# A change to a kernel

A Trainium2 kernel in raw Bass. Each change is traced through the code before it is run; then its result is given, and at the end why.

## The inputs

From the reference program:

~~~python
kernel_name = 'mk_seq_postln_d1_jaxref_r8_d602ba'
_drawn_inputs = setup_inputs
def setup_inputs(seed: int=0):
    np.random.seed(seed)
    _w = jnp.asarray
    def _L0_attn_setup():
        import jax, jax.numpy as jnp
        import numpy as np
        DIM = 128
        N_HEADS = 16
        B, T = (2, 256)
        key = jax.random.key(seed)
        ks = jax.random.split(key, 9)
        s = 1.0 / np.sqrt(DIM)
        return {'x': jax.random.normal(ks[0], (B, T, DIM), dtype=jnp.float32), 'Wq': jax.random.normal(ks[1], (DIM, DIM), dtype=jnp.float32) * s, 'bq': jnp.zeros((DIM,), dtype=jnp.float32), 'Wk': jax.random.normal(ks[2], (DIM, DIM), dtype=jnp.float32) * s, 'bk': jnp.zeros((DIM,), dtype=jnp.float32), 'Wv': jax.random.normal(ks[3], (DIM, DIM), dtype=jnp.float32) * s, 'bv': jnp.zeros((DIM,), dtype=jnp.float32), 'Wo': jax.random.normal(ks[4], (DIM, DIM), dtype=jnp.float32) * s, 'bo': jnp.zeros((DIM,), dtype=jnp.float32)}
    _L0_attn_in = _L0_attn_setup()
    def _L0_ffn_setup():
        import jax, jax.numpy as jnp
        import numpy as np
        B, S, D, E, F = (2, 128, 128, 14, 256)
        key = jax.random.key(seed)
        k0, k1, k2, k3 = jax.random.split(key, 4)
        h = jax.random.normal(k0, (B, S, D), jnp.float32)
        gate_w = jax.random.normal(k1, (E, D), jnp.float32) * 0.02
        w1 = jax.random.normal(k2, (E, D, F), jnp.float32) * (1.0 / np.sqrt(D).astype(np.float32))
        b1 = jnp.zeros((E, F), jnp.float32)
        w2 = jax.random.normal(k3, (E, F, D), jnp.float32) * (1.0 / np.sqrt(F).astype(np.float32))
        b2 = jnp.zeros((E, D), jnp.float32)
        return {'h': h, 'gate_w': gate_w, 'w1': w1, 'b1': b1, 'w2': w2, 'b2': b2}
    _L0_ffn_in = _L0_ffn_setup()
    _d = {'L0_attn_x': _L0_attn_in['x'], 'L0_attn_Wq': _L0_attn_in['Wq'], 'L0_attn_bq': _L0_attn_in['bq'], 'L0_attn_Wk': _L0_attn_in['Wk'], 'L0_attn_bk': _L0_attn_in['bk'], 'L0_attn_Wv': _L0_attn_in['Wv'], 'L0_attn_bv': _L0_attn_in['bv'], 'L0_attn_Wo': _L0_attn_in['Wo'], 'L0_attn_bo': _L0_attn_in['bo'], 'L0_ffn_gate_w': _L0_ffn_in['gate_w'], 'L0_ffn_w1': _L0_ffn_in['w1'], 'L0_ffn_b1': _L0_ffn_in['b1'], 'L0_ffn_w2': _L0_ffn_in['w2'], 'L0_ffn_b2': _L0_ffn_in['b2']}
    _x0 = _d['L0_attn_x']
    _d['L0_attn_x'] = jax.random.normal(jax.random.fold_in(jax.random.key(seed), 1), (8, 512, 128), dtype=_x0.dtype)
    del _x0
    return _d
def setup_inputs(seed=0):
    import zlib
    import numpy as np
    out = dict(_drawn_inputs(seed))
    spreads = {'L0_attn_bq': (0.0, 0.63),
     'L0_attn_bk': (0.0, 0.8),
     'L0_attn_bv': (0.0, 0.1),
     'L0_attn_bo': (0.0, 0.1),
     'L0_ffn_b1': (0.0, 0.348),
     'L0_ffn_b2': (0.0, 0.1)}
    factors = {}
    for name, (base, spread) in spreads.items():
        noise = np.random.default_rng([zlib.crc32(name.encode()), seed]).standard_normal(out[name].shape)
        drawn = base * np.exp(spread * noise) if base else spread * noise
        out[name] = jnp.asarray(drawn.astype(out[name].dtype))
    for name, factor in factors.items():
        out[name] = (out[name] * factor).astype(out[name].dtype)
    return out
~~~

## The kernel

This version passes the check below. Parts that the changes do not touch are left out, as marked.

~~~python
from contextlib import ExitStack
import concourse.bass as bass
from concourse import mybir
ALU = mybir.AluOpType
ACT = mybir.ActivationFunctionType
AX = mybir.AxisListType
F32 = mybir.dt.float32
F32R = mybir.dt.float32r
BF16 = mybir.dt.bfloat16
I32 = mybir.dt.int32
def post_ln_attention_moe(nc, x, xT, WqT, bq, WkT, bk, WvT, bv, WoT, bo, gateT, w1, b1T, w2, b2, out):
    B, T, D = x.shape
    P = 128
    H = 16
    HD = D // H
    NQ = T // P
    NG = H // 4
    E, _, F = w1.shape
    FC = F // P
    NTOK = B * T
    TILES = NTOK // P
    TOPK = 2
    REG = NTOK + P
    ROW = D + 4
    DUMP = E * REG
    STEP = 16
    LAG = 2
    LOOK = 4
    WR = 4
    B1_AT, W2_AT, B2_AT, WCOLS = F, F + FC, 2 * F + FC, 2 * F + FC + D
# ... lines 31 to 36 stand in the diff
    NBANK = 10
    NUNIT = 5
    EB = NQ * E
    with ExitStack() as ctx:
        def sb(name, shape, dt=F32):
            return ctx.enter_context(nc.sbuf_tensor(name, shape, dt))
        def sem(name):
            return ctx.enter_context(nc.semaphore(name))
        dq = nc.dram_tensor("dq", [H, HD, 8, T], BF16).ap()
        dk = nc.dram_tensor("dk", [2, H, HD, 8, T], BF16).ap()
        xs_dram = nc.dram_tensor("xs_dram", [DUMP + P, ROW], F32).ap()
        o_dram = nc.dram_tensor("o_dram", [TOPK * NTOK, D], F32).ap()
        ident = sb("ident", [P, P])
# ... lines 50 to 55 left out
        DG = D + E
# ... lines 57 to 64 left out
        experts = sb("experts", [P, E, WCOLS])
# ... lines 66 to 68 left out
        part = {n: sb(n, [P, T], BF16) for n in ("q_1", "q_2", "q_3", "k_1", "k_2", "k_3")}
# ... lines 70 to 91 left out
        x1s = [[sb(f"x1_{parity}_{choice}", [P, NQ, ROW]) for choice in ("first", "second")]
               for parity in ("even", "odd")]
# ... lines 94 to 101 left out
        top = sb("top", [P, 4, NQ])
# ... lines 103 to 105 left out
        nxt = sb("nxt", [P, E])
        reg0 = sb("reg0", [P, E])
        posf = sb("posf", [P, TOPK, NQ])
        pos = sb("pos", [P, 2, TOPK, NQ], I32)
        slot = sb("slot", [P, TOPK, NQ])
# ... lines 111 to 121 stand in the diff
        xsT = sb("xsT", [P, 2, P])
        w_cur = sb("w_cur", [P, WR, WCOLS])
        hT_sb = sb("hT_sb", [P, 2, F])
        y_sb = probs[:, 0, 0, 0:STEP * D].rearrange("p (n d) -> p n d", d=D)
        diag = probs[:].rearrange("p u h t -> p (u h t)")[:, STEP * D:(STEP + B * TOPK * NQ) * D].rearrange(
# ... lines 127 to 134 left out
        psum = ctx.enter_context(nc.psum_tensor("psum", [P, 8, T], F32))
        ps_s = psum[:, 0:4, :].rearrange("p (s k) t -> p s k t", s=2)
        ps_t = psum[:, 4:6, :]
        ps_o = psum[:, 6, :]
        ps_m = psum[:, 7, :]
        S = {n: sem(n) for n in """
# ... lines 141 to 143 left out
            q_parts k_parts q_left k_left q_stored k_stored m_high m_split
            m_rows st_filled exp_done s_filled s_reduced masked
            pv_filled rz_ready o_ready
# ... lines 147 to 153 stand in the diff
            """.split()}
        ITEMS = ("m", "ot", "q", "k", "va", "vb", "on", "woa", "wob", "rk")
        filled = {n: sem(n + "_filled") for n in ITEMS}
        drained = {n: sem(n + "_drained") for n in ITEMS}
        xs_loaded = [sem(f"xs_loaded_{r}") for r in range(STEP)]
        scattered = [sem(f"scattered_{parity}") for parity in ("even", "odd")]
        y_scattered = [sem(f"y_scattered_{r}") for r in range(STEP)]
# ... lines 161 to 163 left out
        MISC = {
# ... lines 165 to 183 left out
        NTOP = 13
        LAST = {
            "misc": {**{at: item for at, item in MISC.items() if item != "rk"}, (3, 1): "rk"},
            "shared": {**{at: item for at, item in SHARED_AT.items() if item != "rk"}, (3, 2): "rk"},
            "top": {(2, 2): (0, 1, 2, 3, 4, 5), (2, 6): (6,)},
            "rank": {(3, 2): (0, 1, 2)},
            "ln": {(2, 4): (0, 1), (2, 6): (2, 3)},
# ... lines 191 to 196 stand in the diff
        def closing(b):
            return isinstance(b, int) and b == B - 1
        def misc_of(b):
            return LAST["misc"] if closing(b) else MISC
# ... lines 201 to 208 left out
        ORDER = sorted(MISC)
# ... lines 210 to 221 left out
        def batches(eng, body):
            body(-1, 1)
            body(0, 0)
            body(1, 1)
            with eng.Fori(1, (B - 2) // 2) as i:
                body(2 * i, 0)
                body(2 * i + 1, 1)
# ... lines 229 to 262 stand in the diff
            h = g % 2
# ... lines 264 to 270 stand in the diff
            for row in rows:
                eng.dma_start(xs_dram[bass.ds(row, P), :], pad[:]).then_inc(S["padded"], 16)
        block = ctx.enter_context(nc.Block())
        @block.sync
        def _(sp):
            def hold(s, n):
                sp.wait_ge(s, n)
                if not isinstance(n, int):
                    sp.sem_inc(S["sp_turn"], 1)
# ... lines 280 to 327 left out
            def store_parts(b, name, odd):
                if name == "q" or not (isinstance(b, int) and b == 1):
                    for cc in range(NG):
# ... lines 331 to 336 stand in the diff
                    if live(nb):
                        if isinstance(nb, int) and nb == 0 and ncg == 0:
                            sp.wait_ge(S["scratch_set"], 16 * 5)
# ... lines 340 to 355 left out
                    if c == 1 and live(b) and live(b + 1):
                        hold(filled["vb"], b + 1)
                        sp.dma_start(xTv_sb[:], xT[bass.ds(b + 1, 1)].rearrange("b d t -> (b d) t")
                                     ).then_inc(S["xTv_loaded"], 16)
                    if c == 2 and live(b):
                        if not (isinstance(b, int) and b == 0):
# ... lines 362 to 367 stand in the diff
                                     x1s[1 - odd][0][:, :, 0:D]).then_inc(S["xr_copied"], 16)
            for n in (1, 2, 3):
# ... lines 370 to 386 stand in the diff
                u = q % FIN
                if q >= FIN:
                    sp.wait_ge(S["summed"], q - FIN + 1)
                sp.dma_start(fin_o[:, u, :, :, :].rearrange("p i k d -> p (i k d)"),
                             o_dram[q * T * TOPK:(q + 1) * T * TOPK, :].rearrange("(p r) d -> p (r d)", p=P)
                             ).then_inc(o_loaded[u], 16)
            def store_results(q):
                sp.wait_ge(S["fin_ready"], q + 1)
# ... lines 395 to 403 left out
        def _(pool):
# ... lines 405 to 450 left out
            def body(b, odd):
                for c in range(NG):
                    if live(b):
                        n = (b * NG + c) * NBANK
                        for p in range(2):
                            if c == 1 and p == 1 and live(b - 1):
                                reciprocal_spread(b - 1)
                            pr = probs[:, c % 2, p, :]
                            for upto, view in (
                                    (4, pr[:, 0:4 * T].rearrange("p (n t) -> p n t", t=T)[:, :, 0:P]),
                                    (4, pr[:, 2 * T:4 * T].rearrange("p (n t) -> p n t", t=T)[:, :, 3 * P:4 * P]),
                                    (5, pr[:, 4 * T:5 * T].rearrange("p (n t) -> p n t", t=2 * P)[:, :, 0:P])):
                                pool.wait_ge(S["exp_done"], n + 5 * p + upto)
                                turn()
                                pool.affine_select(out=view, in_=view, compare_op=ALU.is_ge, fill=0.0, base=0,
                                                   pattern=[[0, view.shape[1]], [1, P]], channel_multiplier=-1
                                                   ).then_inc(S["masked"], 1)
                            send_rows(b, c, p, odd)
                            if closing(b) and (c, p) == (3, 0):
                                send(b - 1, 1 - odd, range(LAST["early"]))
                            if c == 0 and p == 0 and live(b - 1):
                                add_bias(b - 1)
                    if c == 0 and not live(b) and live(b - 1):
                        add_bias(b - 1)
                        send(b - 2, odd, range(LAST["early"], TOPK * NQ))
                    if c == 1 and not live(b) and live(b - 1):
# ... lines 477 to 482 stand in the diff
                pool.wait_ge(S["x_loaded"], 16 * (b + 1))
                turn()
                if not (isinstance(b, int) and b == 0):
                    pool.wait_ge(drained["wob"], b)
# ... lines 487 to 489 left out
                pool.tensor_tensor(xbo[:], xb[:], bo_bc[:].unsqueeze(1).to_broadcast([P, NQ, D]),
                                   ALU.add).then_inc(S["xbo_ready"], 1)
# ... lines 492 to 508 left out
            def send(b, odd, these):
                if 0 in these:
                    pool.wait_ge(S["pos_ready"], b + 1)
                    turn()
                    pool.wait_ge(S["x1_ids"], TOPK * (b + 1))
# ... lines 514 to 516 left out
                for n in these:
                    k, i = n // NQ, n % NQ
                    turn()
# ... lines 520 to 532 stand in the diff
                    pool.wait_ge(S["clipped"], q + 1)
                    rows = xr[:, q * T:(q + 1) * T]
                    pool.tensor_tensor(rows, rows, fin[:, q % FIN, :], ALU.add).then_inc(S["residual_pool"], 1)
# ... lines 536 to 549 left out
        def _(act):
# ... lines 551 to 577 left out
            def body(b, odd):
                for c in range(NG):
                    for k in range(NBANK):
# ... lines 581 to 586 left out
                        if k == M_AT + 3 and live(owner(b, c, "m")[0]):
                            _, oc, n = owner(b, c, "m")
                            act.wait_ge(drained["m"], n + 1)
                            for row in range(2):
                                act.dma_start(qst[6 + row:P:64, oc, :, :].rearrange("h e (i q) -> h e i q", i=NQ),
                                              nmpart[16 * row:16 * row + 16, oc % 2, :]).then_inc(S["m_rows"], 16)
                        if live(b):
                            exp_bank(b, c, k)
                        ln_at = LAST["ln"] if closing(b) else LN_AT
                        if (c, k) in ln_at and live(b - 1):
                            layernorm_rows(b - 1, ln_at[c, k], 1 - odd)
                        if (c, k) == (LAST["copy"] if closing(b) else (3, 1)) and live(b - 1):
# ... lines 599 to 604 stand in the diff
                                    ob = owner(b, c, name)[0]
                                    if live(ob) and not (isinstance(ob, int) and ob == 0):
                                        take_part(ob, name, n, ps_m)
                        item = MISC.get((c, k - 1) if k else (c - 1, NBANK - 1))
                        if item is None or not live(owner(b, c, item)[0]):
                            continue
                        ob = owner(b, c, item)[0]
                        if item in ("va", "vb"):
                            first = 0 if item == "va" else 2
                            halves = ps_m[:, 0:2 * DG].rearrange("p (i w) -> p i w", i=2)
                            act.wait_ge(filled[item], ob + 1)
# ... lines 616 to 619 left out
                            act.activation(x_lg[:, odd, first:first + 2, :], halves[:, :, D:DG], ACT.Copy
                                           ).then_inc(drained[item], 1)
            act.dma_start(gate_sb[:], gateT).then_inc(S["gate_loaded"], 16)
# ... lines 623 to 633 stand in the diff
                    act.wait_ge(S["xsT_filled"], j + 1)
                    if j >= 2:
                        act.wait_ge(S["h_filled"], j - 1)
                    act.activation(xsT[:, u % 2, :], psum[:, u % 2, 0:P], ACT.Copy).then_inc(S["xsT_copied"], 1)
                j -= 1
                if tile_live(j):
                    u = j % STEP
                    act.wait_ge(S["h_filled"], j + 1)
                    if j >= 2:
                        act.wait_ge(S["y_filled"], j - 1)
                    for ch in range(FC):
# ... lines 645 to 656 stand in the diff
                    diagonal(j - DIAG_FROM)
            for q in range(B):
                act.wait_ge(S["fin_off"], q + 1)
                for n in range(NQ):
                    rows = xr[:, q * T + P * n:q * T + P * n + P]
                    last = act.activation(rows, rows, ACT.Identity, bias=fin_off[:, q % 2, n:n + 1],
                                          scale=fin_rs[:, q % 2, n:n + 1])
                last.then_inc(S["fin_ready"], 1)
        @block.tensor
        def _(pe):
# ... lines 667 to 727 left out
            def project(b, name, bank):
                if isinstance(b, int) and b == 0:
                    pe.wait_ge(S["const_loaded"], 64)
                pe.wait_ge(S["xT_loaded"], 16 * (b + 1))
                pe.matmul(bank, (wq_sb if name == "q" else wk_sb)[:], xT_sb[:], start=True, stop=True,
                          skip_group_check=True).then_inc(filled[name], 1)
            def take_off(b, name, n, bank):
                if isinstance(b, int) and b == 0:
                    pe.wait_ge(S["masks_ready"], 5)
                pe.wait_ge(S[name + "_parts"], 3 * b + n)
                pe.matmul(bank, nident[:], part[f"{name}_{n}"][:], start=False, stop=True, skip_group_check=True
                          ).then_inc(S[name + "_left"], 1)
            def shared(b, c, k, item, odd):
# ... lines 741 to 754 left out
                if item in ("va", "vb"):
                    if isinstance(ob, int) and ob == 0 and item == "va":
                        pe.wait_ge(S["weights_loaded"], 16 * 3)
                    pe.wait_ge(S["xTv_loaded"], 16 * (ob + 1))
                    for n in range(2):
# ... lines 760 to 765 stand in the diff
                        last = pe.matmul(halves[:, n, :], onT_sb[:, P * i:P * i + P], wo_sb[:], start=True, stop=True)
                if item == "rk":
                    pe.wait_ge(S["hot_ready"], ob + 1)
                    pe.matmul(ps_m[:, 0:EB], tri[:], hotb[:].rearrange("p i e -> p (i e)"), start=True, stop=False,
                              skip_group_check=True)
                    for i in range(NQ):
# ... lines 772 to 774 left out
                        last = pe.matmul(ps_m[:, EB:EB + E], ones[:], hotb[:, i, :], start=False, stop=(i == NQ - 1),
                                         skip_group_check=True)
                last.then_inc(filled[item], 1)
            def body(b, odd):
                for c in range(NG):
                    sb_, sc_ = ahead(b, c, 2)
                    pb_, pc_ = ahead(b, c, -1)
                    if isinstance(b, int) and b == -1 and c == 2:
                        pe.wait_ge(S["st_zeroed"], 2)
                        pe.wait_ge(S["idents_ready"], 2)
                        pe.wait_ge(S["masks_ready"], 8)
                        pe.wait_ge(S["const_ready"], 5)
                    for k in range(NBANK):
                        if live(b):
                            score_bank(b, c, k)
                        if k == M_AT and live(ahead(b, c, 1)[0]):
                            turn_maxima(*ahead(b, c, 1))
                        if k in UNIT_AT and live(sb_):
                            score_unit(sb_, sc_, UNIT_AT[k])
                        if k in PV_AT and live(pb_):
# ... lines 795 to 800 stand in the diff
                            for n in (1, 2):
                                if MISC.get((c, k - PART_STEP * n)) == name:
# ... lines 803 to 808 stand in the diff
                pe.matmul(psum[:, 3, 0:E], mean_w[:], gate_sb[:], start=True, stop=True).then_inc(S["gate_means"], 1)
            def fold(part):
                if part == 0:
                    pe.wait_ge(drained["vb"], 1)
                    pe.wait_ge(S["wo_loaded"], 16 * 9)
                    pe.transpose(ps_m[:, 0:P], wo_sb[:, 0:D], ident[:])
                    pe.transpose(ps_m[:, P:2 * P], bo_bc[:], ident[:]).then_inc(S["w_turned"], 1)
                if part == 1:
                    pe.wait_ge(S["w_turned_out"], 1)
                    pe.wait_ge(S["gate_centred"], 1)
                    for n in range(2):
                        last = pe.matmul(ps_m[:, E * n:E * n + E], turned_w[:, n, :], wv_sb[:, D:DG],
                                         start=True, stop=True)
                    last.then_inc(S["gate_folded"], 1)
                if part == 2:
                    pe.wait_ge(S["wo_gated"], 1)
# ... lines 825 to 848 stand in the diff
                    u = j % STEP
                    pe.wait_ge(S["xsT_copied"], j + 1)
                    pe.wait_ge(S["w_copied"], j + 1)
                    if j >= 2:
                        pe.wait_ge(S["gelu_done"], j - 1)
                    for ch in range(FC):
                        last = pe.matmul(psum[:, 2 + u % 2, P * ch:P * ch + P], w_cur[:, u % WR, P * ch:P * ch + P],
                                         xsT[:, u % 2, :], start=True, stop=True)
                    last.then_inc(S["h_filled"], 1)
                j -= 1
# ... lines 859 to 872 stand in the diff
            pe.wait_ge(S["gelu_done"], NT)
            for q in range(B):
                if q == 4:
                    pe.wait_ge(S["y_copied"], NT)
# ... lines 877 to 879 left out
            pe.wait_ge(S["diag_ready"], B * TOPK * NQ)
# ... lines 881 to 888 left out
        def _(dve):
            def linker(s, base):
                n = [0]
                def link(ins):
                    n[0] += 1
                    ins.then_inc(s, 1)
                    dve.wait_ge(s, base + n[0])
                return link
# ... lines 897 to 1002 left out
            def top_part(b, part):
# ... lines 1004 to 1019 left out
                if part == 2:
# ... lines 1021 to 1023 left out
                    dve.scalar_tensor_tensor(out=lg2[:], in0=hot[0][:], scalar=-3e38, in1=lg[:], op0=ALU.mult,
                                             op1=ALU.add).then_inc(link, 1)
                if part == 5:
                    top_wait(b, 10)
                    dve.tensor_tensor(hot[1][:], rev[:], bc(top[:, 3, :]), ALU.is_equal).then_inc(link, 1)
                    top_wait(b, 11)
                    dve.tensor_tensor(hotb[:], hot[0][:], hot[1][:], ALU.add).then_inc(S["hot_ready"], 1)
                if part == 6:
                    dve.tensor_tensor(lgm[:, bass.ds(b * EB, EB)].rearrange("p (i e) -> p i e", i=NQ), lg[:],
# ... lines 1033 to 1038 stand in the diff
                    for k, t in ((0, tmp), (1, tm1)):
                        dve.tensor_tensor(t[:], hot[k][:], rank[:], ALU.mult).then_inc(link, 1)
                if part == 1:
                    for k, t in ((0, tmp), (1, tm1)):
                        dve.wait_ge(link, 5 * b + 2 + k)
                        dve.tensor_reduce(posf[:, k, :], t[:], AX.X, ALU.add).then_inc(link, 1)
# ... lines 1045 to 1049 left out
            def body(b, odd):
                for c in range(NG):
# ... lines 1052 to 1060 left out
                        dve.tensor_copy(experts[:, :, B1_AT:W2_AT], b1_sb[:]).then_inc(S["bias_placed"], 1)
                    sb_, sc_ = ahead(b, c, 2)
                    for k in range(NBANK):
# ... lines 1064 to 1082 left out
                        top_at = LAST["top"] if closing(b) else TOP_AT
                        if (c, k) in top_at and live(b - 1):
                            for part in top_at[c, k]:
                                top_part(b - 1, part)
# ... lines 1087 to 1092 stand in the diff
                        if (c, k) == (3, 9) and isinstance(b, int) and b == B:
# ... lines 1094 to 1149 stand in the diff
                    rows = xr[:, q * T:(q + 1) * T]
                    dve.wait_ge(S["summed"], q + 1)
                    dve.tensor_scalar(fin[:, q % FIN, :], psum[:, q, :], 100.0, -100.0, ALU.min, ALU.max).then_inc(S["clipped"], 1)
# ... lines 1153 to 1197 left out
~~~

## The check

Each version is built for the chip and then run in the instruction-level simulator with its race detector on. The run must end, and the outputs must be finite and agree with the reference within bounds. A version can fail by a data race, a semaphore race, a deadlock, NaN or inf, wrong values, a read of memory that it has not written, or a refusal by the build. The simulator fills memory that was never written with NaN and refuses most reads of bytes that still belong to an earlier tile.

## Change 1, to the kernel above

~~~diff
--- before.py
+++ after.py
@@ -31,6 +31,9 @@
     FIN = 4
     FIN_LAG = 2
     NT = NTOK * TOPK // P + E - 1
+    KNOWN = B - 2
+    FULL = 32
+    assert FULL <= (KNOWN * T * TOPK - E * (P - 1)) // P
     SCALE = 1.0 / float(D) ** 0.5
     EPS = 1e-5
     NEG = -1e30
@@ -111,11 +114,15 @@
         lgm = sb("lgm", [P, TILES * E])
         dm = sb("dm", [P, TILES])
         tabs = sb("tabs", [P, 4, E])
+        unit = sb("unit", [P, E])
+        done = sb("done", [P, E + 1])
+        region = sb("region", [P, E])
+        rest = sb("rest", [P, 1])
         tabs_i = sb("tabs_i", [P, E], I32)
         first_free = sb("first_free", [1, E], I32)
         tile_no = sb("tile_no", [P, 1])
         tile_tab = sb("tile_tab", [P, 2])
-        tile_ei = sb("tile_ei", [2, P], I32)
+        tile_ei = [sb(n, [2, P], I32) for n in ("tiles_first", "tiles_rest")]
         pad = sb("pad", [P, ROW])
         gw = sb("gw", [P, 6, TILES])
         xs = sb("xs", [P, STEP, ROW])
@@ -147,7 +154,7 @@
             gate_loaded wo_loaded gate_means gate_centred w_turned w_turned_out wo_gated gate_folded bv_widened bv_folded bo_folded lg_copied lg_link
             stats_ready aggr_ready vpe_ready rstd_ready moff_link moff_ready x1_ready x1_ids x1b_ready xr_copied
             top_link hot_ready rank_link pos_ready slot_ready
-            gate_exp tab_link tables_ready padded gate_link
+            gate_exp first_link tab_link free_known tables_ready padded gate_link
             xsT_filled xsT_copied w_copied h_filled gelu_done y_filled y_copied
             diag_ready summed clipped residual_pool residual_dve fin_stats fin_aggr fin_vpe fin_rstd fin_neg fin_off
             fin_ready
@@ -191,6 +198,7 @@
             "copy": (2, 8),
             "scatter": {(0, 1): (0, 1), (1, 0): (2, 3), (1, 1): (4,), (2, 0): (5, 6), (2, 1): (7,)},
             "early": 3}
+        TABLE_AT = ((2, 6), (3, 3), (3, 4), (3, 5))
         SCATTER_AT = {(0, 1): (0, 1), (1, 0): (2,), (1, 1): (3,), (2, 0): (4, 5), (2, 1): (6, 7)}
         def live(b):
             return not isinstance(b, int) or 0 <= b < B
@@ -229,34 +237,25 @@
             body(B - 2, 0)
             body(B - 1, 1)
             body(B, 0)
-        def pipeline(eng, step, count, unroll, lag, lookup=None):
-            def body(i, steps):
-                found = [None] * (steps + LOOK)
-                for r in range(steps):
-                    if lookup and r % LOOK == 0:
-                        engine, row, top = lookup
-                        _, found[r:r + LOOK] = nc.values_load_multi_w_load_instructions(
-                            tile_ei[row:row + 1, bass.ds(i * STEP + r, LOOK)], engines=(engine,),
-                            min_val=0, max_val=top,
-                            skip_runtime_bounds_check_because="the table's entries are clamped as they are made")
-                    step(i, r, found[r])
-            body(0, unroll)
-            with eng.Fori(1, count // unroll) as i:
-                body(i, unroll)
-            body(count // unroll, count % unroll)
-            for r in range(count % unroll, count % unroll + lag):
-                step(count // unroll, r, None)
-        def expert_steps(eng, step, lag, lookup=None):
-            pipeline(eng, step, NT, STEP, lag, lookup)
-        def lagged(i, r, lag, unroll=STEP):
-            if isinstance(i, int):
-                j = i * unroll + r - lag
-                return j, j % unroll, j // unroll
-            ii = i - 1 if r < lag else i
-            rr = (r - lag) % unroll
-            return ii * unroll + rr, rr, ii
-        TAB_STEPS = 14
-        DIAG_FROM = 8
+        def lookup(engine, row, top, j):
+            at = j if j < FULL else j - FULL
+            _, found = nc.values_load_multi_w_load_instructions(
+                tile_ei[j >= FULL][row:row + 1, at:at + LOOK], engines=(engine,), min_val=0, max_val=top,
+                skip_runtime_bounds_check_because="the table's entries are clamped as they are made")
+            return found
+        def y_bank(j):
+            return psum[:, 4 + (j % 2 if j < FULL else j % 4), 0:D]
+        TAIL = {
+            "pe": {(1, 0): (0, 1, 2), (1, 4): (3,), (1, 6): (4, 5, 6, 7, 8, 9)},
+            "act": {(1, 0): (0, 1, 2), (1, 4): (3,), (1, 6): (4, 5, 6), (3, 2): (7, 8, 9)},
+            "dve": {(0, 5): (0, 1, 2), (1, 1): (3,), (1, 9): (4,), (2, 1): (5,), (2, 5): (6,), (2, 9): (7,),
+                    (3, 3): (8,), (3, 7): (9,)}}
+        TAIL_STEPS = 10
+        TABLE_STEP = 13
+        OUT_FIRST = 6
+        FIRST_STEPS = 16
+        TAB_STEPS = 13
+        DIAG_FROM = 14
         def tile_live(j, count=NT):
             return not isinstance(j, int) or 0 <= j < count
         def seg(g, j):
@@ -264,7 +263,7 @@
             at = {0: h * T, 1: 2 * T + h * T, 3: 2 * T + h * T + 3 * P, 2: 4 * T + h * 2 * P}[j]
             return at, T - P * j
         def pad_rows(eng, engine, first, end):
-            eng.wait_ge(S["tab_link"], 1)
+            eng.wait_ge(S["free_known"], 1)
             _, rows = nc.values_load_multi_w_load_instructions(
                 first_free[0:1, first:end], engines=(engine,), min_val=0, max_val=DUMP,
                 skip_runtime_bounds_check_because="a region holds every token and a tile more")
@@ -331,6 +330,14 @@
                         hold(qk_loaded[cc], (b if name == "q" else b - 1) * 48)
                 for n in (1, 2, 3):
                     store_part(b, name, n, odd)
+            def load_tiles(first, end):
+                for j in range(first, end):
+                    if (j - first) % LOOK == 0:
+                        found = lookup(mybir.EngineType.SP, 1, DUMP, j)
+                    if j >= STEP:
+                        sp.wait_ge(y_scattered[j % STEP], 16 * (j // STEP))
+                    sp.dma_start(xs[:, j % STEP, :], xs_dram[bass.ds(found[(j - first) % LOOK], P), :]
+                                 ).then_inc(xs_loaded[j % STEP], 16)
             def body(b, odd):
                 for c in range(NG):
                     nb, ncg = ahead(b, c, 3)
@@ -362,6 +369,11 @@
                             hold(S["xbo_ready"], b)
                         sp.dma_start(xb[:], x[bass.ds(b, 1)].rearrange("b (i p) d -> p (b i) d", p=P)
                                      ).then_inc(S["x_loaded"], 16)
+                    if c == 0 and isinstance(b, int) and b == B:
+                        sp.wait_ge(S["tables_ready"], 1)
+                        for parity in range(2):
+                            sp.wait_ge(scattered[parity], KNOWN // 2 * NQ * TOPK * 16)
+                        load_tiles(0, STEP)
                     if c == 2 and live(b - 1):
                         hold(S["x1_ready"], b * NQ)
                         sp.dma_start(xr[:, bass.ds((b - 1) * T, T)].rearrange("p (i d) -> p i d", i=NQ),
@@ -370,17 +382,15 @@
                 store_part(0, "k", n, 0)
                 store_part(0, "q", n, 0)
             batches(sp, body)
+            load_tiles(STEP, STEP + LOOK)
             pad_rows(sp, mybir.EngineType.SP, 0, E // 2)
             sp.dma_start(xs_dram[DUMP:DUMP + P, :], pad[:]).then_inc(S["padded"], 16)
+            load_tiles(STEP + LOOK, FULL)
             sp.wait_ge(S["padded"], 16 * (E + 1))
             for parity in range(2):
                 sp.wait_ge(scattered[parity], B // 2 * NQ * TOPK * 16)
-            sp.wait_ge(S["tables_ready"], 1)
-            def step(i, r, found):
-                if not (isinstance(i, int) and i == 0):
-                    hold(y_scattered[r], 16 * i)
-                sp.dma_start(xs[:, r, :], xs_dram[bass.ds(found, P), :]).then_inc(xs_loaded[r], 16)
-            expert_steps(sp, step, 0, (mybir.EngineType.SP, 1, DUMP))
+            sp.wait_ge(S["tables_ready"], 2)
+            load_tiles(FULL, NT)
             for n in range(STEP):
                 sp.wait_ge(y_scattered[n], 16 * -(-(NT - n) // STEP))
             def load_results(q):
@@ -477,6 +487,8 @@
                         reciprocal_spread(b - 1)
                     if c == 2 and live(b - 1):
                         place_ids(b - 1, 1 - odd)
+                    if c == 2 and isinstance(b, int) and b == B:
+                        put_out(0, OUT_FIRST)
                     if c == 3 and isinstance(b, int) and b == B:
                         send(b - 1, 1 - odd, range(TOPK * NQ))
             def add_bias(b):
@@ -520,13 +532,15 @@
                     pool.indirect_dma_start(
                         xs_dram, bass.IndirectOffsetOnAxis(pos[:, odd, k, i:i + 1], 0), x1s[odd][k][:, i, :], None,
                         bounds_check=DUMP - 1).then_inc(scattered[odd], 16)
+            def put_out(first, end):
+                for j in range(first, end):
+                    u = j % STEP
+                    pool.wait_ge(S["y_copied"], j + 1)
+                    pool.indirect_dma_start(
+                        o_dram, bass.IndirectOffsetOnAxis(xs[:, u, D:D + 1].bitcast(I32), 0), y_sb[:, u, :], None,
+                        bounds_check=TOPK * NTOK - 1, oob_is_err=False).then_inc(y_scattered[u], 16)
             batches(pool, body)
-            for j in range(NT):
-                u = j % STEP
-                pool.wait_ge(S["y_copied"], j + 1)
-                pool.indirect_dma_start(
-                    o_dram, bass.IndirectOffsetOnAxis(xs[:, u, D:D + 1].bitcast(I32), 0), y_sb[:, u, :], None,
-                    bounds_check=TOPK * NTOK - 1, oob_is_err=False).then_inc(y_scattered[u], 16)
+            put_out(OUT_FIRST, NT)
             pool.wait_ge(S["xr_copied"], 16 * B)
             for q in range(B + 1):
                 if q < B and q % 2 == 0:
@@ -599,6 +613,9 @@
                             act.wait_ge(S["x1_ready"], NQ * b)
                             act.activation(x1s[1 - odd][1][:, :, 0:D], x1s[1 - odd][0][:, :, 0:D], ACT.Copy
                                            ).then_inc(S["x1b_ready"], 1)
+                        if isinstance(b, int) and b == B:
+                            for j in TAIL["act"].get((c, k), ()):
+                                step(j)
                         for name in ("q", "k"):
                             for n in (1, 2, 3):
                                 if MISC.get((c, k - 1 - PART_STEP * (n - 1))) == name:
@@ -623,11 +640,6 @@
             for n in (1, 2, 3):
                 take_part(0, "k", n, ps_t[:, 0, :])
                 take_part(0, "q", n, ps_m)
-            batches(act, body)
-            pad_rows(act, mybir.EngineType.Activation, E // 2, E)
-            act.wait_ge(S["top_link"], NTOP * B)
-            act.activation(lgm[:], lgm[:], ACT.Exp).then_inc(S["gate_exp"], 1)
-            act.activation(dm[:], dm[:], ACT.Exp).then_inc(S["gate_exp"], 1)
             def step(j):
                 if tile_live(j):
                     u = j % STEP
@@ -645,12 +657,18 @@
                         last = act.activation(hT_sb[:, u % 2, P * ch:P * ch + P], psum[:, 2 + u % 2, P * ch:P * ch + P],
                                               ACT.Gelu, bias=w_cur[:, u % WR, B1_AT + ch:B1_AT + ch + 1])
                     last.then_inc(S["gelu_done"], 1)
+            batches(act, body)
+            act.wait_ge(S["top_link"], NTOP * B)
+            act.activation(lgm[:], lgm[:], ACT.Exp).then_inc(S["gate_exp"], 1)
+            act.activation(dm[:], dm[:], ACT.Exp).then_inc(S["gate_exp"], 1)
             def diagonal(n):
                 q, k, i = n // (TOPK * NQ), n // NQ % TOPK, n % NQ
                 act.activation(diag[:, q, k, i, :], ident[:], ACT.Copy,
                                scale=gw[:, 4 + k, q * NQ + i:q * NQ + i + 1]).then_inc(S["diag_ready"], 1)
-            for j in range(NT + 1):
+            for j in range(TAIL_STEPS, NT + 1):
                 step(j)
+                if j == TABLE_STEP:
+                    pad_rows(act, mybir.EngineType.Activation, E // 2, E)
                 if j == DIAG_FROM:
                     act.wait_ge(S["gate_link"], 8)
                 if DIAG_FROM <= j < DIAG_FROM + B * TOPK * NQ:
@@ -760,6 +778,8 @@
                         i = n if item == "va" else n + 2
                         last = pe.matmul(halves[:, n, :], xTv_sb[:, P * i:P * i + P], wv_sb[:], start=True, stop=True)
                 if item in ("woa", "wob"):
+                    if closing(ob) and item == "woa":
+                        pe.wait_ge(S["tables_ready"], 1)
                     pe.wait_ge(drained["on"], ob + 1)
                     for n in range(2):
                         i = n if item == "woa" else n + 2
@@ -795,6 +815,11 @@
                             pv(pb_, pc_, PV_AT[k])
                         if isinstance(b, int) and (b, c) == (0, 2) and k in FOLD_AT:
                             fold(FOLD_AT[k])
+                        if isinstance(b, int) and b == B:
+                            for j in TAIL["pe"].get((c, k), ()):
+                                step(j)
+                        if closing(b) and (c, k) == TABLE_AT[1]:
+                            turn_table(0)
                         if (c, k) in misc_of(b):
                             shared(b, c, k, misc_of(b)[c, k], odd)
                         for name in ("q", "k"):
@@ -803,6 +828,14 @@
                                     ob = owner(b, c, name)[0]
                                     if live(ob) and not (isinstance(ob, int) and ob == 0):
                                         take_off(ob, name, n, ps_m)
+            def turn_table(n):
+                if n == 0:
+                    pe.wait_ge(drained["rk"], B - 1)
+                    pe.wait_ge(S["first_link"], FIRST_STEPS)
+                else:
+                    pe.wait_ge(drained["rk"], B)
+                    pe.wait_ge(S["tab_link"], TAB_STEPS)
+                pe.transpose(ps_m[0:2, 0:P], tile_tab[:], ident[:]).then_inc(S["tab_T"], 1)
             def centre_gate():
                 pe.wait_ge(S["gate_loaded"], 16)
                 pe.wait_ge(S["const_ready"], 2)
@@ -825,24 +858,15 @@
                     pe.wait_ge(S["lg_copied"], 1)
                     pe.wait_ge(S["bv_widened"], 1)
                     pe.matmul(ps_m[:, 0:DG], bv_wide[:], wo_sb[:], start=True, stop=True).then_inc(S["bv_folded"], 1)
-            project(0, "k", ps_t[:, 0, :])
-            project(0, "q", ps_m)
-            for n in (1, 2):
-                take_off(0, "k", n, ps_t[:, 0, :])
-                take_off(0, "q", n, ps_m)
-            centre_gate()
-            batches(pe, body)
-            pe.wait_ge(drained["rk"], B)
-            pe.wait_ge(S["tab_link"], TAB_STEPS)
-            pe.transpose(ps_m[0:2, 0:P], tile_tab[:], ident[:]).then_inc(S["tab_T"], 1)
-            pe.wait_ge(S["experts_loaded"], 16 * 3)
-            pe.wait_ge(S["tables_ready"], 1)
             def step(j):
                 if tile_live(j):
                     r = j % STEP
                     pe.wait_ge(xs_loaded[r], 16 * (j // STEP + 1))
                     if j >= 2:
                         pe.wait_ge(S["xsT_copied"], j - 1)
+                    else:
+                        pe.wait_ge(S["s_reduced"], NUNIT * NG * B)
+                        pe.wait_ge(S["experts_loaded"], 16 * 3)
                     pe.transpose(psum[:, r % 2, 0:P], xs[:, r, 0:D], ident[:]).then_inc(S["xsT_filled"], 1)
                 j -= 1
                 if tile_live(j):
@@ -859,14 +883,31 @@
                 if tile_live(j):
                     u = j % STEP
                     pe.wait_ge(S["gelu_done"], j + 1)
-                    if j >= 4:
+                    if j < 2:
+                        pe.wait_ge(S["exp_done"], NBANK * NG * B)
+                    elif j < FULL + 2:
+                        pe.wait_ge(S["y_copied"], j - 1)
+                    elif j == FULL + 2:
+                        pe.wait_ge(drained["ot"], NG * B)
+                    elif j == FULL + 3:
+                        pe.wait_ge(S["tables_ready"], 2)
+                    if j >= FULL + 4:
                         pe.wait_ge(S["y_copied"], j - 3)
                     for ch in range(FC):
-                        last = pe.matmul(psum[:, 4 + u % 4, 0:D], hT_sb[:, u % 2, P * ch:P * ch + P],
+                        last = pe.matmul(y_bank(j), hT_sb[:, u % 2, P * ch:P * ch + P],
                                          w_cur[:, u % WR, W2_AT + P * ch:W2_AT + P * ch + D],
                                          start=(ch == 0), stop=(ch == FC - 1))
                     last.then_inc(S["y_filled"], 1)
-            for j in range(NT + LAG):
+            project(0, "k", ps_t[:, 0, :])
+            project(0, "q", ps_m)
+            for n in (1, 2):
+                take_off(0, "k", n, ps_t[:, 0, :])
+                take_off(0, "q", n, ps_m)
+            centre_gate()
+            batches(pe, body)
+            for j in range(TAIL_STEPS, NT + LAG):
+                if j == TABLE_STEP:
+                    turn_table(1)
                 step(j)
             pe.wait_ge(S["xr_copied"], 16 * B)
             pe.wait_ge(S["xsT_copied"], NT)
@@ -1033,6 +1074,95 @@
                                       bc(top[:, 0, :]), ALU.subtract).then_inc(link, 1)
                     dve.tensor_tensor(dm[:, bass.ds(b * NQ, NQ)], top[:, 2, :], top[:, 0, :], ALU.subtract
                                       ).then_inc(link, 1)
+            def tiles(table, last_part, by):
+                rows_of, tiles_of = tabs[:, 0, :], tabs[:, 1, :]
+                table(dve.tensor_tensor(rows_of, nxt[:], reg0[:], ALU.subtract))
+                table(dve.tensor_scalar(rows_of, rows_of, 1.0 / P, last_part - 0.5 + 1.0 / 512, ALU.mult, ALU.add))
+                table(dve.tensor_copy(tabs_i[:], rows_of))
+                table(dve.tensor_copy(tiles_of, tabs_i[:]))
+            def entries(table):
+                passed, moved, upto, step_to = (tabs[:, n, :] for n in range(4))
+                table(dve.tensor_scalar(passed, upto, tile_no[:, 0:1], None, ALU.is_le))
+                table(dve.tensor_tensor(moved, passed, step_to, ALU.mult))
+                table(dve.tensor_reduce(tile_tab[:], tabs[:, 0:2, :], AX.X, ALU.add))
+            def clamps(table):
+                table(dve.tensor_scalar(tile_tab[:, 0:1], tile_tab[:, 0:1], float(E - 1), float(WCOLS), ALU.min,
+                                        ALU.mult))
+                table(dve.tensor_scalar(tile_tab[:, 1:2], tile_tab[:, 1:2], float(DUMP), None, ALU.min))
+            def first_table(part):
+                tiles_of, upto, step_to = (tabs[:, n, :] for n in range(1, 4))
+                if part == 0:
+                    dve.wait_ge(S["iota_ready"], 7)
+                    dve.wait_ge(drained["rk"], KNOWN)
+                    table = linker(S["first_link"], 0)
+                    table(dve.memset(unit[:], 1.0))
+                    tiles(table, 0.0, None)
+                    table(dve.tensor_tensor_scan(upto, unit[:], tiles_of, 0.0, ALU.mult, ALU.add))
+                    table(dve.tensor_scalar(step_to, tiles_of, -float(P), float(REG), ALU.mult, ALU.add))
+                    table(dve.tensor_tensor(region[:], upto, tiles_of, ALU.subtract))
+                    table(dve.tensor_scalar(region[:], region[:], -1.0, float(FULL), ALU.mult, ALU.add))
+                    table(dve.scalar_tensor_tensor(out=done[:, 0:E], in0=region[:], scalar=0.0, in1=tiles_of,
+                                                   op0=ALU.max, op1=ALU.min))
+                    entries(table)
+                    table(dve.scalar_tensor_tensor(out=tile_tab[:, 1:2], in0=tile_no[:], scalar=float(P),
+                                                   in1=tile_tab[:, 1:2], op0=ALU.mult, op1=ALU.add))
+                    clamps(table)
+                else:
+                    table = linker(S["first_link"], FIRST_STEPS)
+                    table(dve.memset(done[:, E:E + 1], 0.0))
+                    table(dve.tensor_tensor(region[:], done[:, 1:E + 1], done[:, 0:E], ALU.subtract))
+                    table(dve.tensor_scalar(region[:], region[:], float(P), float(REG), ALU.mult, ALU.add))
+                    table(dve.tensor_tensor(rest[:], tile_no[:], done[:, 0:1], ALU.add))
+            def second_table():
+                dve.wait_ge(drained["rk"], B)
+                dve.tensor_copy(first_free[:], nxt[0:1, :]).then_inc(S["free_known"], 1)
+                table = linker(S["tab_link"], 0)
+                tiles_of, upto, step_to = (tabs[:, n, :] for n in range(1, 4))
+                tiles(table, (P - 1.0) / P, None)
+                table(dve.tensor_tensor(tiles_of, tiles_of, done[:, 0:E], ALU.subtract))
+                table(dve.tensor_tensor_scan(upto, unit[:], tiles_of, 0.0, ALU.mult, ALU.add))
+                table(dve.scalar_tensor_tensor(out=step_to, in0=tiles_of, scalar=-float(P), in1=region[:],
+                                               op0=ALU.mult, op1=ALU.add))
+                entries(table)
+                table(dve.scalar_tensor_tensor(out=tile_tab[:, 1:2], in0=rest[:], scalar=float(P),
+                                               in1=tile_tab[:, 1:2], op0=ALU.mult, op1=ALU.add))
+                clamps(table)
+            def take_table(n):
+                dve.wait_ge(S["tab_T"], n + 1)
+                dve.tensor_copy(tile_ei[n][:], ps_m[0:2, 0:P]).then_inc(S["tables_ready"], 1)
+                dve.wait_ge(S["tables_ready"], n + 1)
+            found = {}
+            def step(j):
+                if j == 0:
+                    dve.wait_ge(S["bias_placed"], 1)
+                    dve.wait_ge(S["experts_loaded"], 16 * 3)
+                y_of = j - WR
+                if tile_live(y_of):
+                    if y_of == 0:
+                        dve.wait_ge(S["pv_filled"], NG * B - 1)
+                    dve.wait_ge(S["y_filled"], y_of + 1)
+                    dve.tensor_tensor(y_sb[:, y_of % STEP, :], y_bank(y_of), w_cur[:, y_of % WR, B2_AT:WCOLS], ALU.add
+                                      ).then_inc(S["y_copied"], 1)
+                if tile_live(j):
+                    if (j if j < FULL else j - FULL) % LOOK == 0:
+                        found[j // LOOK] = lookup(mybir.EngineType.DVE, 0, (E - 1) * WCOLS, j)
+                    if j >= WR:
+                        dve.wait_ge(S["y_copied"], j - WR + 1)
+                    dve.tensor_copy(w_cur[:, j % WR, :],
+                                    experts[:].rearrange("p e f -> p (e f)")[:, bass.ds(found[j // LOOK][j % LOOK], WCOLS)]
+                                    ).then_inc(S["w_copied"], 1)
+            def gates():
+                dve.wait_ge(S["gate_exp"], 2)
+                gate = linker(S["gate_link"], 0)
+                g = lambda n: gw[:, n, :]
+                gate(dve.tensor_reduce(g(0), lgm[:].rearrange("p (t e) -> p t e", e=E), AX.X, ALU.add))
+                gate(dve.reciprocal(g(1), g(0)))
+                gate(dve.tensor_tensor(g(2), dm[:], g(1), ALU.mult))
+                gate(dve.tensor_tensor(g(0), g(1), g(2), ALU.add))
+                gate(dve.tensor_scalar(g(0), g(0), 1e-10, None, ALU.max))
+                gate(dve.reciprocal(g(3), g(0)))
+                gate(dve.tensor_tensor(g(4), g(1), g(3), ALU.mult))
+                gate(dve.tensor_tensor(g(5), g(2), g(3), ALU.mult))
             def rank_part(b, part, odd):
                 link = S["rank_link"]
                 if part == 0:
@@ -1087,6 +1217,15 @@
                         if (c, k) in RANK_AT and live(b - 2) and live(b):
                             for n in RANK_AT[c, k]:
                                 rank_part(b - 2, n, odd)
+                        if isinstance(b, int) and b == B:
+                            for j in TAIL["dve"].get((c, k), ()):
+                                step(j)
+                        if closing(b) and (c, k) == TABLE_AT[0]:
+                            first_table(0)
+                        if closing(b) and (c, k) == TABLE_AT[2]:
+                            take_table(0)
+                        if closing(b) and (c, k) == TABLE_AT[3]:
+                            first_table(1)
                         if closing(b) and (c, k) in LAST["rank"]:
                             for n in LAST["rank"][c, k]:
                                 rank_part(b - 1, n, 1 - odd)
@@ -1094,56 +1233,13 @@
                             for n in range(3):
                                 rank_part(b - 1, n, 1 - odd)
             batches(dve, body)
-            dve.wait_ge(S["iota_ready"], 7)
-            dve.wait_ge(drained["rk"], B)
-            tab = linker(S["tab_link"], 0)
-            rows_of, tiles_of, upto, step_to = (tabs[:, n, :] for n in range(4))
-            tab(dve.tensor_copy(first_free[:], nxt[0:1, :]))
-            tab(dve.tensor_tensor(rows_of, nxt[:], reg0[:], ALU.subtract))
-            tab(dve.tensor_scalar(rows_of, rows_of, 1.0 / P, (P - 1.0) / P - 0.5 + 1.0 / 512, ALU.mult, ALU.add))
-            tab(dve.tensor_copy(tabs_i[:], rows_of))
-            tab(dve.tensor_copy(tiles_of, tabs_i[:]))
-            tab(dve.memset(rows_of, 1.0))
-            tab(dve.tensor_tensor_scan(upto, rows_of, tiles_of, 0.0, ALU.mult, ALU.add))
-            tab(dve.tensor_scalar(step_to, tiles_of, -float(P), float(REG), ALU.mult, ALU.add))
-            passed, moved = tabs[:, 0, :], tabs[:, 1, :]
-            tab(dve.tensor_scalar(passed, upto, tile_no[:, 0:1], None, ALU.is_le))
-            tab(dve.tensor_tensor(moved, passed, step_to, ALU.mult))
-            tab(dve.tensor_reduce(tile_tab[:], tabs[:, 0:2, :], AX.X, ALU.add))
-            tab(dve.scalar_tensor_tensor(out=tile_tab[:, 1:2], in0=tile_no[:], scalar=float(P), in1=tile_tab[:, 1:2],
-                                         op0=ALU.mult, op1=ALU.add))
-            tab(dve.tensor_scalar(tile_tab[:, 0:1], tile_tab[:, 0:1], float(E - 1), float(WCOLS), ALU.min, ALU.mult))
-            tab(dve.tensor_scalar(tile_tab[:, 1:2], tile_tab[:, 1:2], float(DUMP), None, ALU.min))
-            dve.wait_ge(S["tab_T"], 1)
-            dve.tensor_copy(tile_ei[:], ps_m[0:2, 0:P]).then_inc(S["tables_ready"], 1)
-            dve.wait_ge(S["tables_ready"], 1)
-            dve.wait_ge(S["bias_placed"], 1)
-            dve.wait_ge(S["experts_loaded"], 16 * 3)
-            def step(i, r, found):
-                j, u, _ = lagged(i, r, WR)
-                if tile_live(j):
-                    dve.wait_ge(S["y_filled"], j + 1)
-                    dve.tensor_tensor(y_sb[:, u, :], psum[:, 4 + u % 4, 0:D], w_cur[:, u % WR, B2_AT:WCOLS],
-                                      ALU.add).then_inc(S["y_copied"], 1)
-                j, u, _ = lagged(i, r, 0)
-                if tile_live(j):
-                    if not (isinstance(j, int) and j < WR):
-                        dve.wait_ge(S["y_copied"], j - WR + 1)
-                    dve.tensor_copy(w_cur[:, u % WR, :],
-                                    experts[:].rearrange("p e f -> p (e f)")[:, bass.ds(found, WCOLS)]
-                                    ).then_inc(S["w_copied"], 1)
-            dve.wait_ge(S["gate_exp"], 2)
-            gate = linker(S["gate_link"], 0)
-            g = lambda n: gw[:, n, :]
-            gate(dve.tensor_reduce(g(0), lgm[:].rearrange("p (t e) -> p t e", e=E), AX.X, ALU.add))
-            gate(dve.reciprocal(g(1), g(0)))
-            gate(dve.tensor_tensor(g(2), dm[:], g(1), ALU.mult))
-            gate(dve.tensor_tensor(g(0), g(1), g(2), ALU.add))
-            gate(dve.tensor_scalar(g(0), g(0), 1e-10, None, ALU.max))
-            gate(dve.reciprocal(g(3), g(0)))
-            gate(dve.tensor_tensor(g(4), g(1), g(3), ALU.mult))
-            gate(dve.tensor_tensor(g(5), g(2), g(3), ALU.mult))
-            expert_steps(dve, step, WR, (mybir.EngineType.DVE, 0, (E - 1) * WCOLS))
+            second_table()
+            for j in range(TAIL_STEPS, NT + WR):
+                if j == TABLE_STEP:
+                    take_table(1)
+                step(j)
+                if j == TABLE_STEP:
+                    gates()
             dve.wait_ge(S["xr_copied"], 16 * B)
             for q in range(B + 1):
                 if q < B:
~~~

### Trace

1. Hunks in order.
- Constants `KNOWN`, `FULL`, with an assert.
- SBUF `unit`, `done`, `region`, `rest`; `tile_ei` becomes two tables.
- Semaphores `first_link`, `free_known`.
- `TABLE_AT`. `pipeline` is removed in favour of `lookup`, `y_bank`, `TAIL` and step constants.
- `pad_rows` waits `free_known`.
- SP: `load_tiles` in four pieces, the first inside body(B).
- Pool: `put_out`, six tiles inside body(B).
- ACT: steps 0 to 9 inside body(B), `pad_rows` after step 13.
- PE: `woa` waits the table; `turn_table`; waits on banks 0, 1 and 4 to 7; steps 0 to 9 inside body(B).
- DVE: two tables, `take_table`, `step`, `gates`, and their placement.

2. Constants. B=8, T=512, E=14, so NT=64+13=77, KNOWN=6. The assert gives (6144-1778)//128=34, and 32<=34 holds. The second table serves j=32..76; its last lookup is 44:48 of 128 columns. FULL is a multiple of LOOK, and the pieces start at 0, 16, 20 and 32, so every group of four begins with a fresh lookup. DVE keeps `found[j // LOOK]`: step 10 uses the values taken at step 8.

3. First table arithmetic. `rows/128 - 0.5 + 1/512` rounded: k tiles exactly gives k-0.498, which rounds to k; k and 127 rows gives k+0.494, also k. That is a floor. At least 34 full tiles exist, so entries 0..31 are all full. `done` is min(max(32-start,0),tiles). It reads `tiles_of` before `entries` overwrites `tabs[:, 1, :]`. Link count: 1+4+1+1+1+1+1+3+1+2=16, equal to `FIRST_STEPS`.

4. Second table. `last_part=(P-1)/P` makes a ceiling, minus `done`. Count 4+1+1+1+3+1+2=13, equal to `TAB_STEPS`. For an entry in expert e the row is 128(n+done0) + sum(REG + 128(done[e'+1]-done[e']) - 128 rem), which telescopes to e*REG + 128 done_e + 128(n - sum rem). Past the end, `done[:, E]`=0 leaves DUMP plus something nonnegative, clamped to DUMP. `done[:, E:E+1]` is written by the memset in part 1 before `region` reads it, with a link wait between.

5. Is `nxt` exactly batches 0..5 at (2,6) of body 7? `drained["rk"]>=6` is awaited, and batch 6's `rk` item, which adds to `nxt`, is at (3,2), later on the same DVE queue; the linked wait after the subtraction finishes the read first. RANK_AT itself is left out; batch 5's scatters begin at (0,1), which suggests its ranks come before.

6. Can a tile load read rows not yet scattered? SP waits `scattered[parity]` for 3*8*16=384. Could batch 6's increments stand in for batch 4's? Batch 6 sends from the same `x1s[0]`, whose rewriting must follow batch 4's scatters, and `send` waits for `pos_ready` and `x1_ids`. The guarding lines are left out; nothing printed disturbs them. Scatters of batches 6 and 7 land at rows past the known count of each region, while the first 32 tiles lie wholly below it. Pad rows start at the final `nxt`, so they are disjoint as well. Tiles from 32 wait for `padded` 240 and scattered 512.

7. Table transport. PE at (3,3) waits `drained["rk"]>=7`; rk for batch 6 is filled at (3,1) and drained by DVE at (3,2). DVE takes it at (3,4). Does a later ps_m write overrun the read? Batch 7's `woa` waits `tables_ready>=1`. The "on" item before it has hidden code, but it needs the last group's results, which by the pipeline's shape DVE handles later. The second `tile_tab` write follows `take_table(0)`, which waited `tab_T`.

8. PSUM. Banks 0..3 were score banks: PE waits `s_reduced>=160`=5*4*8. Banks 4, 5: y0 and y1 wait `exp_done>=320`. For y2..y33, `y_copied>=j-1` means tile j-2 is out, with banks alternating. y32 uses bank 4, y33 bank 5, y34 bank 6 after `drained["ot"]>=32`, y35 bank 7 after `tables_ready>=2`, y36 bank 4 with `y_copied>=33`, so y32 is out. No bank is rewritten while DVE reads.

9. `y_sb` lies in `probs[:, 0, 0]`. DVE's first write waits `pv_filled>=31`, which includes group (7,2), the last of parity 0; (7,3) uses parity 1. `diag` starts at ACT step 14, behind `gate_link>=8`, which DVE raises after all batches. Diagonals 14..77 are 64, and `range(TAIL_STEPS, NT + 1)` ends at 77.

10. Deadlock in body 8. PE steps 4..9 sit at (1,6). Step 4 writes y2 and needs `y_copied>=1`, from DVE step 4 at (1,9). Step 5's y3 needs 2, from DVE (2,1). Step 7's y5 needs `gelu_done>=6` (ACT step 6) and `y_copied>=4` (DVE step 7, (2,9)). Step 8's h7 needs `xsT_copied>=8`, ACT step 7 at (3,2). ACT step 7 needs xsT_filled 8 and h_filled 7, both from PE step 7. DVE step 9 at (3,7) needs y_filled 6, again PE step 7. The chain closes.

11. What remains is whether DVE before (1,9), or ACT and DVE before (3,2) and (3,7), need a PE item of body 8 placed after (1,6), such as wob. MISC is left out. The printed spacing (step 3 alone at (1,4), which needs no y copy, and the blocking ones at (1,6)) fits attention's last items lying before. Rank for batch 7 is at (3,9), after (3,7), so a late rk is harmless.

12. Pool blocks in `put_out(0, 6)` until DVE (3,7); `place_ids` comes first in that column and the send comes after, matching ranks at (3,9). SP's tiles 16..19 wait y_scattered[0..3], which `put_out` gives. Tiles from 20 need slots 4 and 5, given too, then the later `put_out`. y15 needs PE step 17, whose tile 17 is already loaded, so `load_tiles(20, 32)` finishes. ACT pads after step 13, needing tiles only up to 13, so SP's padded wait ends.

13. `take_table(1)` before DVE step 13 needs PE step 12: w_copied 12 is DVE step 11, y_copied 9 is DVE step 12, and gelu_done 11 is ACT step 11. All precede. `gates` after step 13 needs `gate_exp`, raised by ACT right after its batches.

14. Slot reuse. The xs load of j waits y_scattered of j-16, which also orders the `y_sb` rewrite through PE and DVE, and each xs_loaded semaphore has one load in flight. w_cur slot j waits `y_copied>=j-3`. Same-engine table steps are linked with waits, as the Trainium skill's VectorE page demands for read after write.

15. Names: `step`, `turn_table` and `take_table` are defined before each `batches` call. Operands are SBUF, or a single PSUM input on DVE. Growth is about 700 bytes per partition; the total cannot be formed.

16. Weighing: no printed line fails. The riskiest access is the early read of `xs_dram` beside live scatters, closed by the floor table and the 384 waits. Remaining doubt is MISC placement against the (1,6) block. The forecast is a pass.

Verdict before the run: it passes the check (chance of passing: 79 in 100).

### Result

The version passed the check.

## Why change 1 passed

A near version deadlocked:

~~~text
DeadlockException: Deadlock detected!
simulate(): machine quiescent with 8 timeline(s) still parked — deadlock:
  The program has branches, so an instruction said to be still to come may never run.
  Core 0: PE is stuck at I-7251 (Matmult, kernel.py:839): tab_link (Sem166) is 13 and must be >= 14. Everything found on this core that adds to it has run; DVE I-9743 (TensorScalarPtr, kernel.py:1092) is the last in program order.
  Core 0: SP is stuck at I-10664 (FusedRegOps, just before kernel.py:340): y_scattered_9 (Sem237) is 0 and must be >= 16. PL I-2276 (DMACopy, kernel.py:540) would add 16, but comes 1 instruction after I-2275, where PL is stuck; 4 more instructions would add to it.
[cut]
~~~

From that version to this one:

~~~diff
--- before.py
+++ after.py
@@ -256,5 +256,4 @@
         FIRST_STEPS = 16
         TAB_STEPS = 13
-        TAB_STEPS = 14
         DIAG_FROM = 14
         def tile_live(j, count=NT):
~~~

The code's own counting decides the case: `table(...)` raises `tab_link` once per instruction, so PE's wait must equal the number of linked steps in `second_table`. They are 4 in `tiles`, the subtraction of `done`, the scan, the step row, 3 in `entries`, the row multiply-add and 2 in `clamps`: 13. `first_free` now raises `free_known`, outside the chain. `TAB_STEPS = 13` matches. `turn_table(1)` therefore transposes `tile_tab` after the last clamp and can still start.

The near version kept a later `TAB_STEPS = 14`, which overrides it. Its message says exactly this: PE is stuck because `tab_link` "is 13 and must be >= 14", and everything that adds to it has run; the last, I-9743, is likely the final clamp. `tab_T` then never reaches 2, so `take_table(1)` likely holds DVE before its step 13, the one that copies y9. Pool's `put_out` likely waits for `y_copied` 10, just before the DMA that would raise `y_scattered_9`, and SP waits for that semaphore to load tile 25.

On a chip. No chip run of this version is shown, and a pass in the simulator leaves that open.

The trace in hindsight. The forecast was right. Step 4 decided it: it summed the linked steps as 4+1+1+1+3+1+2=13 and matched `TAB_STEPS`, the very count that the near version gets wrong. Step 13 rightly orders PE step 12 before the second table is taken. Steps 5, 6, 7 and 11 leaned on left-out lines: RANK_AT, the waits guarding `x1s`, the "on" item and MISC. The pass settles for the simulator that body 8 does not deadlock with the (1,6) block, and that no race was detected on the early `xs_dram` loads; it does not show which hidden line orders them.

To carry over. When a chain of semaphore-linked steps is rewritten or one step moves to another semaphore, recount the increments through every helper and compare with the constant that the other engine awaits, checking that no later assignment overrides it.
